# A change to a kernel

A Trainium2 kernel in raw Bass for eight cores. Each change is traced through the code before it is run; then its result is given, and at the end why.

## The inputs

From the reference program:

~~~python
kernel_name = 'mk_recurrent_d1_jaxref_4096_84cf19'
def setup_inputs(seed: int = 0):
    np.random.seed(seed)
    _w = jnp.asarray
    def _L0_attn_setup():
        import math
        import jax, jax.numpy as jnp
        import numpy as np
        NUM_HEADS = 32
        HIDDEN = 4096
        HEAD_DIM = HIDDEN // NUM_HEADS
        NEG_INF = -1e+30
        def _alibi_slopes(n: int) -> jnp.ndarray:
            cp2 = 2 ** math.floor(math.log2(n))
            base = 2.0 ** (-2.0 ** (-(math.log2(cp2) - 3)))
            slopes = base ** np.arange(1, cp2 + 1, dtype=np.float64)
            if cp2 != n:
                extra_base = 2.0 ** (-2.0 ** (-(math.log2(2 * cp2) - 3)))
                rem = min(cp2, n - cp2)
                extra = extra_base ** np.arange(1, 1 + 2 * rem, 2, dtype=np.float64)
                slopes = np.concatenate([slopes, extra])
            return jnp.asarray(slopes, dtype=jnp.float32)
        key = jax.random.key(seed)
        k1, k2, k3 = jax.random.split(key, 3)
        B, S = (2, 2048)
        hidden_states = jax.random.normal(k1, (B, S, HIDDEN), dtype=jnp.float32)
        Wqkv = jax.random.normal(k2, (HIDDEN, NUM_HEADS * HEAD_DIM + 2 * HEAD_DIM), dtype=jnp.float32) * 0.02
        Wo = jax.random.normal(k3, (HIDDEN, HIDDEN), dtype=jnp.float32) * 0.02
        return {'hidden_states': hidden_states, 'Wqkv': Wqkv, 'Wo': Wo}
    _L0_attn_in = _L0_attn_setup()
    def _L0_ffn_setup():
        import jax, jax.numpy as jnp
        import numpy as np
        HIDDEN = 4096
        INTER = 11008
        SPARSITY = 0.5
        def _ternary_weight(key, out_dim, in_dim, sparsity):
            k_mask, k_sign = jax.random.split(key)
            nonzero = jax.random.bernoulli(k_mask, 1.0 - sparsity, (out_dim, in_dim))
            sign = jnp.where(jax.random.bernoulli(k_sign, 0.5, (out_dim, in_dim)), 1.0, -1.0)
            return (nonzero * sign).astype(jnp.float32)
        key = jax.random.key(seed)
        kx, kg, ku, kd, ksg, ksu, ksd = jax.random.split(key, 7)
        x = jax.random.normal(kx, (4, 2048, HIDDEN), dtype=jnp.float32)
        Wg = _ternary_weight(kg, INTER, HIDDEN, SPARSITY)
        Wu = _ternary_weight(ku, INTER, HIDDEN, SPARSITY)
        Wd = _ternary_weight(kd, HIDDEN, INTER, SPARSITY)
        ag = jax.random.uniform(ksg, (INTER,), dtype=jnp.float32, minval=0.5, maxval=1.5) / np.sqrt(HIDDEN)
        au = jax.random.uniform(ksu, (INTER,), dtype=jnp.float32, minval=0.5, maxval=1.5) / np.sqrt(HIDDEN)
        ad = jax.random.uniform(ksd, (HIDDEN,), dtype=jnp.float32, minval=0.5, maxval=1.5) / np.sqrt(INTER)
        return {'x': x, 'Wg': Wg, 'Wu': Wu, 'Wd': Wd, 'ag': ag, 'au': au, 'ad': ad}
    _L0_ffn_in = _L0_ffn_setup()
    _d = {
        "L0_attn_hidden_states": _L0_attn_in["hidden_states"],
        "L0_attn_Wqkv": _L0_attn_in["Wqkv"],
        "L0_attn_Wo": _L0_attn_in["Wo"],
        "L0_ffn_Wg": _L0_ffn_in["Wg"],
        "L0_ffn_Wu": _L0_ffn_in["Wu"],
        "L0_ffn_Wd": _L0_ffn_in["Wd"],
        "L0_ffn_ag": _L0_ffn_in["ag"],
        "L0_ffn_au": _L0_ffn_in["au"],
        "L0_ffn_ad": _L0_ffn_in["ad"],
    }
    _x0 = _d["L0_attn_hidden_states"]
    _d["L0_attn_hidden_states"] = jax.random.normal(jax.random.fold_in(jax.random.key(seed), 1), (2, 4096, 4096), dtype=_x0.dtype)
    del _x0
    return _d
~~~

## The kernel

This version passes the check below. Parts that the changes do not touch are left out, as marked.

~~~python
import math
from contextlib import ExitStack
import numpy as np
import concourse.bass as bass
import concourse.mybir as mybir
from concourse.bass_utils import run_bass_kernel_spmd
F32 = mybir.dt.float32
BF16 = mybir.dt.bfloat16
AF = mybir.ActivationFunctionType
ALU = mybir.AluOpType
AX = mybir.AxisListType
B, S, HID, NH, DH, INTER = 2, 4096, 4096, 32, 128, 11008
HC = HID // 128
IC = INTER // 128
NBLK = S // 128
OWN = 32
TQ = NBLK * OWN
OTH = 128 - OWN
SCALE = 1.0 / math.sqrt(DH)
EPS = 1e-5
NEG = -1e30
NU = 2 * NH
SLOTS = 32
LAG = 4
RING = 4
TAIL = 5
def _alibi_slopes(n=NH):
    cp2 = 2 ** math.floor(math.log2(n))
    base = 2.0 ** (-(2.0 ** (-(math.log2(cp2) - 3))))
    slopes = base ** np.arange(1, cp2 + 1, dtype=np.float64)
    if cp2 != n:
        extra_base = 2.0 ** (-(2.0 ** (-(math.log2(2 * cp2) - 3))))
        rem = min(cp2, n - cp2)
        extra = extra_base ** np.arange(1, 1 + 2 * rem, 2, dtype=np.float64)
        slopes = np.concatenate([slopes, extra])
    return slopes.astype(np.float64)
SLOPES = _alibi_slopes()
NCH = (16, 32)
def width(half, c):
    return 512 - 32 * (c - 16 * half) if c >= 16 * half else 512
UOFF = ([], [])
UTOT = []
for _h in (0, 1):
    _o = 0
    for _c in range(NCH[_h]):
        UOFF[_h].append(_o)
        _o += width(_h, _c)
    UTOT.append(_o)
def cum(n):
    return 48 * (n // 2) + 16 * (n % 2)
def slot_chunk(n, t):
    if n < 0 or n >= NU:
        return None
    if n % 2 == 1:
        return t
    return t // 2 if t % 2 == 0 else None
M = {}
_c = 16512
def _put(name, nbytes):
    global _c
    M[name] = _c
    _c = (_c + nbytes + 31) // 32 * 32
_put("ones_bf", 256); _put("I_bf", 256); _put("idf", 512)
_put("ag_t", 344); _put("au_t", 344); _put("ad_t", 128)
_put("kpos", 128); _put("skp", 256); _put("mask", 128)
_put("bst", 384); _put("mv", 16); _put("varp", 8); _put("lcol", 8); _put("rstd", 8)
_put("mx", 16); _put("mhi", 8); _put("mlo", 8)
assert _c <= 19840, _c
M["xn"] = 19840
M["ktsb"] = 85376
M["vk"] = 93568
M["u0"] = 101760
M["u1"] = 119168
# ... lines 74 to 76 left out
M["rz"] = 181632
M["at"] = 183680
M["wring"] = 185728
M["sgs"] = 218496
M["hst"] = 222592
M["xtile"] = 101760
M["xntok"] = 134528
M["vT"] = 150912
M["wkv"] = 159104
M["xcv"] = 175488
assert M["xcv"] + 49152 <= 229344
M["atT"] = 101760
M["wo"] = 167296
M["sst"] = 183680
M["hA"] = 19840
M["hB"] = 191872
M["hC"] = 101760
# ... lines 94 to 96 left out
M["xE"] = 187776
assert M["xE"] + 4096 <= 191872 and M["hB"] + 18 * 2048 <= 229344
WDP = ((0, 22), (22, 44), (44, 65), (65, 86))
HLOADS = [("hA", 0, 10), ("hA", 10, 20), ("hA", 20, 30), ("hA", 30, 40),
          ("hB", 40, 49), ("hB", 49, 58),
          ("hC", 58, 67), ("hC", 67, 76), ("hC", 76, 86)]
S_BK = (4, 5)
PV_BK, RS_BK = 6, 7
def main_items():
    ffn = [(kind, ic) for ic in range(IC) for kind in ("g", "u")]
    items, done = [("q", 0)], 0
    total = len(ffn) + NH - 1 - TAIL
    for h in range(1, NH):
        upto = int(total * (2 * h - 1) / (NU + 1) - h) // 2 * 2
        items += ffn[done:upto] + [("q", h)]
        done = upto
    return items + ffn[done:]
ITEMS = main_items()
NPAIR = 32 * len(ITEMS)
def schedule():
    ev = [("ln", 0)]
    for i in range(32):
        if i + 1 < 32:
            ev.append(("ln", i + 1))
        ev.append(("nm", i))
        for g in range(8):
            ev.append(("tr", i, g))
        if i in (3, 7):
            ev.append(("kv", i // 4))
        if i >= 8 and (i - 8) % 3 == 2:
            ev.append(("kv", 2 + (i - 8) // 3))
    for q in range(8):
        ev.append(("vt", q))
    pos, released = 0, 0
    def main(upto):
        nonlocal pos
        if upto > pos:
            ev.append(("m", pos, upto))
            pos = upto
    def release():
        nonlocal released
        while released < pos // 32:
            ev.append(("rel", released))
            released += 1
    main(32)
    release()
    bound = 12
    total = NPAIR - 32 - 32 * TAIL
    for n in range(NU + 1):
        base = 32 + total * n // (NU + 1)
        share = 32 + total * (n + 1) // (NU + 1) - base - bound
        load = []
        for t in range(SLOTS):
            w = 300
            for m in (n - 1, n):
                c = slot_chunk(m, t)
                w += 0 if c is None else width(m % 2, c)
            load.append(w)
        acc = 0
        for t in range(SLOTS):
            ev.append(("pair", n, t))
            release()
            acc += load[t]
            main(base + share * acc // sum(load))
        main(base + share + 8)
        ev.append(("top", n))
        release()
        main(base + share + bound)
        ev.append(("spread", n))
    while pos < NPAIR:
        main(min(NPAIR, (pos // 32 + 1) * 32))
        release()
    return ev
def build_nc():
    nc = bass.Bass("TRN2", target_bir_lowering=False)
    def din(name, shape):
        return nc.dram_tensor(name, shape, F32, kind="ExternalInput").ap()
# ... lines 174 to 188 left out
    outT = nc.dram_tensor("outT", [HC, 128, TQ], F32, kind="ExternalOutput").ap()
    h_d = nc.dram_tensor("h_d", [IC, 128, TQ], BF16, kind="Internal").ap()
    at_d = nc.dram_tensor("at_d", [NH, 128, TQ], BF16, kind="Internal").ap()
    s_d = nc.dram_tensor("s_d", [HC, 128, TQ], F32, kind="Internal").ap()
    def sb(name, shape, dt, at=None, off=0):
        return nc.alloc_sbuf_tensor_at(name, shape, dt, offset=M[at or name] + off).ap()
    ones_bf = sb("ones_bf", [128, 128], BF16)
    I_bf = sb("I_bf", [128, 128], BF16)
# ... lines 197 to 203 left out
    bst = sb("bst", [128, 2, 48], F32)
    mv = sb("mv", [128, 2, 2], F32)
    varp = sb("varp", [128, 2, 1], F32)
    lcol = sb("lcol", [128, 2, 1], F32)
# ... lines 208 to 210 left out
    mlo = sb("mlo", [128, 4], BF16)
    xn = sb("xn", [128, HC, TQ], BF16)
    ktsb = sb("ktsb", [128, S], BF16)
    vk = sb("vk", [128, NBLK, 128], BF16)
    ub = [sb("u0", [128, UTOT[0]], F32), sb("u1", [128, UTOT[1]], F32)]
    pb = [sb("p0", [128, 2 * UTOT[0]], BF16, at="u0"),
          sb("p1", [128, 2 * UTOT[1]], BF16, at="u1")]
    acc = sb("acc", [128, 2, 512], F32)
    mb = sb("mb", [128, 2, 512], F32)
    qt = sb("qt", [128, 2, TQ], BF16)
    rz = sb("rz", [128, 512], F32)
    at = sb("at", [128, 2, 512], BF16)
    wring = sb("wring", [128, RING, HC, 128], BF16)
    sgs = sb("sgs", [128, 2, 512], F32)
    hst = sb("hst", [128, 2, TQ], BF16)
    xtile = sb("xtile", [128, 2, HID], F32)
    xntok = sb("xntok", [128, 2, HID], BF16)
    vT = sb("vT", [128, S], BF16)
    wkv = sb("wkv", [128, 2, HC, 128], BF16)
    xcv = [sb(f"xcv{i}", [128, HC, 384], BF16, at="xcv", off=i * 24576) for i in (0, 1)]
    atT = sb("atT", [128, NH, TQ], BF16)
    wo = sb("wo", [128, 2, HC, 128], BF16)
    sst = sb("sst", [128, 2, TQ], F32)
    hreg = {"hA": (sb("hA", [128, 40, TQ], BF16), 0),
            "hB": (sb("hB", [128, 18, TQ], BF16), 40),
            "hC": (sb("hC", [128, 28, TQ], BF16), 58)}
# ... lines 237 to 240 left out
    def hview(ic, half):
        reg = "hA" if ic < 40 else "hB" if ic < 58 else "hC"
        t, o = hreg[reg]
        return t[:, ic - o, 512 * half:512 * half + 512]
    ktv = ktsb.rearrange("d (j r) -> d j r", r=128)
    vTv = vT.rearrange("d (j r) -> d j r", r=128)
    P = nc.alloc_psum_tensor("P", [128, 8, 512], F32).ap()
    est = ExitStack()
    SM = {}
    names = ["c0", "c1", "c2", "c3", "c4", "c5", "c6", "c7", "ones",
             "x0", "x1", "bs", "mvs", "stat", "ln", "rstd", "xn", "trp", "trev", "wkv", "kv",
             "kve", "vtp", "vte",
             "qt", "skp", "s", "u", "mk", "ac", "acc", "tm", "mxr", "mh", "mx",
             "mbp", "mbe", "w", "p", "pv", "rs", "rz", "at", "atd0", "atd1",
             "w0", "w1", "w2", "w3", "fm", "sil", "h", "hd0", "hd1",
             "atl", "wo0", "wo1", "om", "oa", "ob", "sd0", "sd1",
             "wd0", "wd1", "wd2", "wd3", "ea", "dm", "gE", "gs", "o", "sl0", "sl1",
             "xl0", "xl1", "out0", "out1"]
    names += [f"hl{j}" for j in range(len(HLOADS))]
    for s_ in names:
        SM[s_] = est.enter_context(nc.semaphore("s_" + s_))
    sched = schedule()
    with nc.Block() as block:
        @block.sync
        def _(q):
            consts = ((idf, ident), (ag_t, agd), (au_t, aud), (ad_t, addv), (kpos, kposd),
                      (mask, maskd))
            for j, (dst, src) in enumerate(consts):
                q.dma_start(dst[:], src[:, :]).then_inc(SM[f"c{j}"], 16)
            for i in range(32):
                if i >= 2:
                    q.wait_ge(SM["xn"], i - 1)
                src = (x_own[i * 128:(i + 1) * 128, :] if i < 8
                       else x_oth[(i - 8) * 128:(i - 7) * 128, :])
                q.dma_start(xtile[:, i % 2, :], src).then_inc(SM[f"x{i % 2}"], 16)
            def at_store(m):
                q.wait_ge(SM["at"], m + 1)
                q.dma_start(at_d[m // 2, :, 512 * (m % 2):512 * (m % 2) + 512], at[:, m % 2, :]
                            ).then_inc(SM[f"atd{m % 2}"], 16)
                if m == NU - 1:
                    q.wait_ge(SM["atd0"], 16 * NH)
                    q.wait_ge(SM["atd1"], 16 * NH)
                    q.wait_ge(SM["pv"], cum(NU))
                    q.wait_ge(SM["rs"], NU)
                    for j in range(8):
                        q.dma_start(atT[:, 4 * j:4 * j + 4, :],
                                    at_d[4 * j:4 * j + 4, :, :].rearrange("h d t -> d h t")
                                    ).then_inc(SM["atl"], 16)
            def h_store(ic):
                q.wait_ge(SM["h"], ic + 1)
                q.dma_start(h_d[ic, :, :], hst[:, ic % 2, :]).then_inc(SM[f"hd{ic % 2}"], 16)
            for ev in sched:
                if ev[0] == "spread" and ev[1] >= 1:
                    at_store(ev[1] - 1)
                elif ev[0] == "rel" and ITEMS[ev[1]][0] == "u":
                    h_store(ITEMS[ev[1]][1])
            q.wait_ge(SM["hd0"], 16 * 43)
            q.wait_ge(SM["hd1"], 16 * 43)
            q.wait_ge(SM["fm"], len(ITEMS))
            for j, (reg, lo, hi) in enumerate(HLOADS[:6]):
                t, o = hreg[reg]
                q.dma_start(t[:, lo - o:hi - o, :],
                            h_d[lo:hi, :, :].rearrange("c p t -> p c t")
                            ).then_inc(SM[f"hl{j}"], 16)
            for oc in range(HC):
                q.wait_ge(SM["oa"], oc + 1)
                q.wait_ge(SM["ob"], oc + 1)
                q.dma_start(s_d[oc, :, :], sst[:, oc % 2, :]).then_inc(SM[f"sd{oc % 2}"], 16)
            for j, (reg, lo, hi) in enumerate(HLOADS):
                if j >= 6:
                    t, o = hreg[reg]
                    q.dma_start(t[:, lo - o:hi - o, :],
                                h_d[lo:hi, :, :].rearrange("c p t -> p c t")
                                ).then_inc(SM[f"hl{j}"], 16)
            q.wait_ge(SM["sd0"], 16 * 16)
# ... lines 316 to 329 left out
                                ).then_inc(SM[f"xl{half}"], 16)
            q.wait_ge(SM["out0"], 16 * HC)
            q.wait_ge(SM["out1"], 16 * HC)
        @block.gpsimd
        def _(g):
            g.dma_start(I_bf[:], ident[:, :]).then_inc(SM["c6"], 16)
            for f in range(2):
                g.dma_start(wkv[:, f, :, :], wkv4[f, :, :, :]).then_inc(SM["wkv"], 16)
            g.wait_ge(SM["vte"], 8)
            g.wait_ge(SM["kv"], 20)
            for k, (kind, idx) in enumerate(ITEMS):
                if k >= RING:
                    g.wait_ge(SM["fm"], k - RING + 1)
                src = {"q": wq4, "g": wg4, "u": wu4}[kind][idx, :, :, :]
                g.dma_start(wring[:, k % RING, :, :], src).then_inc(SM[f"w{k % RING}"], 16)
            g.wait_ge(SM["at"], NU)
            for oc in range(HC):
                if oc >= 2:
                    g.wait_ge(SM["om"], oc - 1)
                g.dma_start(wo[:, oc % 2, :, :], wo4[oc, :, :, :]
                            ).then_inc(SM[f"wo{oc % 2}"], 16)
            g.wait_ge(SM["om"], HC)
            for oc in range(HC):
                for pc, (lo, hi) in enumerate(WDP):
                    if oc >= 1:
                        g.wait_ge(SM["dm"], 4 * (oc - 1) + pc + 1)
                    g.dma_start(wd[:, pc, 0:hi - lo, :], wd4[oc, :, lo:hi, :]
                                ).then_inc(SM[f"wd{pc}"], 16)
        @block.tensor
        def _(t):
# ... lines 360 to 362 left out
            def tr(i, g):
                k = 8 * i + g
                t.wait_ge(SM["xn"], i + 1)
                if k >= 2:
                    t.wait_ge(SM["trev"], k - 1)
                for c in range(4):
                    cc = 4 * g + c
                    ins = t.matmul(P[:, S_BK[k % 2], c * 128:(c + 1) * 128],
                                   xntok[:, i % 2, cc * 128:(cc + 1) * 128], I_bf[:],
                                   start=True, stop=True)
                ins.then_inc(SM["trp"], 1)
            def kv(x):
                t.wait_ge(SM["wkv"], 32)
                t.wait_ge(SM["trev"], 32 * (x + 1) if x < 2 else 64 + 24 * (x - 1))
                if x >= 1:
                    t.wait_ge(SM["kve"], 2 * x)
                for f in range(2):
                    for cc in range(HC):
                        if x < 2:
                            out = P[:, (PV_BK, RS_BK)[f], :]
                            rhs = xn[:, cc, 512 * x:512 * x + 512]
                        else:
                            out = P[:, (PV_BK, RS_BK)[f], 0:384]
                            rhs = xcv[x % 2][:, cc, :]
                        ins = t.matmul(out, wkv[:, f, cc, :], rhs,
                                       start=(cc == 0), stop=(cc == HC - 1))
                    ins.then_inc(SM["kv"], 1)
            def vt(q):
                t.wait_ge(SM["kve"], 20)
                if q >= 2:
                    t.wait_ge(SM["vte"], q - 1)
                else:
                    t.wait_ge(SM["trev"], 256)
                for c in range(4):
                    j = 4 * q + c
                    ins = t.matmul(P[:, S_BK[q % 2], c * 128:(c + 1) * 128],
                                   vT[:, j * 128:(j + 1) * 128], I_bf[:], start=True, stop=True)
                ins.then_inc(SM["vtp"], 1)
            def main(lo, hi):
                for p in range(lo, hi):
                    k, cc = p // 32, p % 32
                    st = 2 * (k % 2)
                    if cc == 0:
                        t.wait_ge(SM[f"w{k % RING}"], 16 * (k // RING + 1))
                        if k >= 2:
                            kind, idx = ITEMS[k - 2]
                            t.wait_ge(SM[{"q": "qt", "g": "sil", "u": "h"}[kind]], idx + 1)
                    for half in range(2):
                        ins = t.matmul(P[:, st + half, :], wring[:, k % RING, cc, :],
                                       xn[:, cc, 512 * half:512 * half + 512],
                                       start=(cc == 0), stop=(cc == HC - 1))
                    if cc == HC - 1:
                        ins.then_inc(SM["fm"], 1)
            def score(n, c):
                h, half = n // 2, n % 2
                k = cum(n) + c
                N = width(half, c)
                if c == 0:
                    t.wait_ge(SM["qt"], h + 1)
                    if n == 0:
                        t.wait_ge(SM["vte"], 8)
                    else:
                        t.wait_ge(SM["mxr"], n)
                elif c == 1 and n >= 1:
                    t.wait_ge(SM["mbe"], n)
                if k >= 2:
                    t.wait_ge(SM["u"], k - 1)
                t.matmul(P[:, S_BK[k % 2], 0:N], ktsb[:, c * 128:(c + 1) * 128],
                         qt[:, h % 2, 512 * half + 512 - N:512 * half + 512],
                         start=True, stop=True).then_inc(SM["s"], 1)
            def weigh(n, c):
                half = n % 2
                k = cum(n) + c
                N = width(half, c)
                first, last_c = c == 0, c == NCH[half] - 1
                t.wait_ge(SM["p"], k + 1)
                if first and n >= 1:
                    t.wait_ge(SM["at"], n)
                pr = pb[half][:, 2 * UOFF[half][c]:2 * UOFF[half][c] + N]
                t.matmul(P[:, PV_BK, 512 - N:512], vk[:, c, :], pr, start=first, stop=last_c
                         ).then_inc(SM["pv"], 1)
            def row_sums(n):
                half = n % 2
                if n >= 1:
                    t.wait_ge(SM["rz"], n)
                for c in range(NCH[half]):
                    N = width(half, c)
                    o = 2 * UOFF[half][c]
                    ins = t.matmul(P[:, RS_BK, 512 - N:512], ones_bf[:], pb[half][:, o:o + N],
                                   start=(c == 0), stop=(c == NCH[half] - 1))
                ins.then_inc(SM["rs"], 1)
            def top(n):
                t.wait_ge(SM["acc"], n + 1)
                t.wait_ge(SM["u"], cum(n + 1))
                for b in range(4):
                    ins = t.transpose(P[:, S_BK[0], b * 128:(b + 1) * 128],
                                      acc[:, n % 2, b * 128:(b + 1) * 128], idf[:])
                ins.then_inc(SM["tm"], 1)
            def spread(n):
                t.wait_ge(SM["mx"], n + 1)
                for b in range(4):
                    o = P[:, S_BK[1], b * 128:(b + 1) * 128]
                    t.matmul(o, mhi[:, b:b + 1].to_broadcast([128, 128]), I_bf[:],
                             start=True, stop=False)
                    ins = t.matmul(o, mlo[:, b:b + 1].to_broadcast([128, 128]), I_bf[:],
                                   start=False, stop=True)
                ins.then_inc(SM["mbp"], 1)
            def pair(n, s_):
                c = slot_chunk(n, s_)
                if c is not None:
                    score(n, c)
                if n >= 1 and s_ >= LAG:
                    c = slot_chunk(n - 1, s_ - LAG)
                    if c is not None:
                        weigh(n - 1, c)
            def flush(n):
                for s_ in range(SLOTS - LAG, SLOTS):
                    c = slot_chunk(n, s_)
                    if c is not None:
                        weigh(n, c)
            for ev in sched:
                if ev[0] == "tr":
                    tr(ev[1], ev[2])
                elif ev[0] == "kv":
                    kv(ev[1])
                elif ev[0] == "vt":
                    vt(ev[1])
                elif ev[0] == "m":
                    main(ev[1], ev[2])
                elif ev[0] == "pair":
                    pair(ev[1], ev[2])
                elif ev[0] == "top":
                    if ev[1] < NU:
                        top(ev[1])
                    if ev[1] >= 1:
                        flush(ev[1] - 1)
                        row_sums(ev[1] - 1)
                elif ev[0] == "spread" and ev[1] < NU:
                    spread(ev[1])
            t.wait_ge(SM["atl"], 16 * 8)
            t.wait_ge(SM["h"], IC)
            t.wait_ge(SM["sil"], IC)
            for oc in range(HC):
                t.wait_ge(SM[f"wo{oc % 2}"], 16 * (oc // 2 + 1))
                if oc >= 4:
                    t.wait_ge(SM["oa"], oc - 3)
                    t.wait_ge(SM["ob"], oc - 3)
                for cc in range(NH):
                    for half in range(2):
                        ins = t.matmul(P[:, (2 * oc + half) % 8, :], wo[:, oc % 2, cc, :],
                                       atT[:, cc, 512 * half:512 * half + 512],
                                       start=(cc == 0), stop=(cc == NH - 1))
                ins.then_inc(SM["om"], 1)
            t.wait_ge(SM["oa"], HC)
            t.wait_ge(SM["ob"], HC)
            first_ic = {lo: j for j, (_, lo, _) in enumerate(HLOADS)}
            for oc in range(HC):
                if oc >= 4:
                    t.wait_ge(SM["gE"], 2 * oc - 6)
                for pc, (lo, hi) in enumerate(WDP):
                    t.wait_ge(SM[f"wd{pc}"], 16 * (oc + 1))
                    for ic in range(lo, hi):
                        if oc == 0 and ic in first_ic:
                            t.wait_ge(SM[f"hl{first_ic[ic]}"], 16)
                        for half in range(2):
                            ins = t.matmul(P[:, 2 * (oc % 4) + half, :], wd[:, pc, ic - lo, :],
                                           hview(ic, half), start=(ic == 0), stop=(ic == IC - 1))
                            if ic == IC - 1 and half == 0:
                                ins.then_inc(SM["ea"], 1)
                    ins.then_inc(SM["dm"], 1)
        @block.vector
        def _(v):
# ... lines 535 to 538 left out
            nac = [0]
            def ln(i):
                v.wait_ge(SM[f"x{i % 2}"], 16 * (i // 2 + 1))
                for j in range(8):
                    ins = v.bn_stats(bst[:, i % 2, j * 6:(j + 1) * 6],
                                     xtile[:, i % 2, j * 512:(j + 1) * 512])
                ins.then_inc(SM["bs"], 1)
                v.wait_ge(SM["bs"], i + 1)
                v.bn_aggr(mv[:, i % 2, :], bst[:, i % 2, :]).then_inc(SM["mvs"], 1)
                v.wait_ge(SM["mvs"], i + 1)
                v.tensor_scalar_add(varp[:, i % 2, :], mv[:, i % 2, 1:2], EPS
                                    ).then_inc(SM["stat"], 1)
            def nm(i):
                v.wait_ge(SM["rstd"], i + 1)
                if i >= 2:
                    v.wait_ge(SM["trp"], 8 * (i - 1))
                v.tensor_scalar(xntok[:, i % 2, :], xtile[:, i % 2, :], mv[:, i % 2, 0:1],
                                rstd[:, i % 2, 0:1], ALU.subtract, ALU.mult
                                ).then_inc(SM["xn"], 1)
            def head_bias(h):
                v.tensor_scalar(skp[:, h % 2, :], kpos[:], float(SLOPES[h]), None, ALU.mult
                                ).then_inc(SM["skp"], 1)
            def shift(n, c):
                half = n % 2
                N = width(half, c)
                o = UOFF[half][c]
                if c == 0:
                    v.wait_ge(SM["mbe"], n + 1)
                    v.wait_ge(SM["ac"], cum(n + 1))
                v.tensor_tensor(ub[half][:, o:o + N], ub[half][:, o:o + N],
                                mb[:, n % 2, 512 - N:512], ALU.subtract).then_inc(SM["w"], 1)
            def greatest(n, c):
                half = n % 2
                N = width(half, c)
                o = UOFF[half][c]
                v.wait_ge(SM["u"], cum(n) + c + 1)
                if c >= 16 * half:
                    v.tensor_tensor(ub[half][:, o:o + OWN], ub[half][:, o:o + OWN], mask[:],
                                    ALU.add).then_inc(SM["mk"], 1)
                    nmk[0] += 1
# ... lines 579 to 583 left out
                else:
                    v.wait_ge(SM["ac"], nac[0])
                    ins = v.tensor_tensor(acc[:, n % 2, 512 - N:512],
                                          acc[:, n % 2, 512 - N:512], ub[half][:, o:o + N],
                                          ALU.max)
                ins.then_inc(SM["ac"], 1)
                nac[0] += 1
                if c == NCH[half] - 1:
                    v.wait_ge(SM["ac"], nac[0])
                    v.nop().then_inc(SM["acc"], 1)
            def pair(n, s_):
                if n < NU and s_ == 0 and n % 2 == 0 and n // 2 + 1 < NH:
                    head_bias(n // 2 + 1)
                if n >= 1:
                    c = slot_chunk(n - 1, s_)
                    if c is not None:
                        shift(n - 1, c)
                c = slot_chunk(n, s_)
                if c is not None:
                    greatest(n, c)
            def top(n):
                v.wait_ge(SM["tm"], n + 1)
                if n >= 1:
                    v.wait_ge(SM["mbp"], n)
                v.tensor_reduce(mx[:], P[:, S_BK[0], :].rearrange("p (b k) -> p b k", k=128),
                                AX.X, ALU.max).then_inc(SM["mxr"], 1)
                v.wait_ge(SM["mxr"], n + 1)
                v.tensor_copy(mhi[:], mx[:]).then_inc(SM["mh"], 1)
                v.wait_ge(SM["mh"], n + 1)
                v.tensor_tensor(mlo[:], mx[:], mhi[:], ALU.subtract).then_inc(SM["mx"], 1)
            def norm(m):
                v.wait_ge(SM["rs"], m + 1)
                v.reciprocal(rz[:], P[:, RS_BK, :]).then_inc(SM["rz"], 1)
                v.wait_ge(SM["rz"], m + 1)
                v.wait_ge(SM["pv"], cum(m + 1))
                if m >= 2:
                    v.wait_ge(SM[f"atd{m % 2}"], 16 * (m // 2))
                v.tensor_tensor(at[:, m % 2, :], P[:, PV_BK, :], rz[:], ALU.mult
                                ).then_inc(SM["at"], 1)
            def ffn(k, ic):
                st = 2 * (k % 2)
                v.wait_ge(SM["fm"], k + 1)
                v.wait_ge(SM["sil"], ic + 1)
                if ic >= 2:
                    v.wait_ge(SM[f"hd{ic % 2}"], 16 * (ic // 2))
                v.scalar_tensor_tensor(hst[:, ic % 2, :].rearrange("p (b k) -> p b k", k=512),
                                       P[:, st:st + 2, :], au_t[:, ic:ic + 1],
                                       sgs[:, :, :], ALU.mult, ALU.mult
                                       ).then_inc(SM["h"], 1)
# ... lines 633 to 665 left out
        def _(s):
            s.wait_ge(SM["c1"], 16)
            s.wait_ge(SM["c3"], 16)
            def ln(i):
                s.wait_ge(SM["stat"], i + 1)
                s.activation(lcol[:, i % 2, :], varp[:, i % 2, :], AF.Ln).then_inc(SM["ln"], 1)
                s.wait_ge(SM["ln"], i + 1)
                if i >= 2:
                    s.wait_ge(SM["xn"], i - 1)
                s.activation(rstd[:, i % 2, :], lcol[:, i % 2, :], AF.Exp, scale=-0.5
                             ).then_inc(SM["rstd"], 1)
            def tr(i, g):
                k = 8 * i + g
                s.wait_ge(SM["trp"], k + 1)
                if i < 8:
                    dst = xn[:, 4 * g:4 * g + 4, i * 128:(i + 1) * 128]
                else:
                    x, j = (i - 8) // 3, (i - 8) % 3
                    if x >= 2 and j == 0 and g == 0:
                        s.wait_ge(SM["kv"], 2 * (x + 1))
                    dst = xcv[x % 2][:, 4 * g:4 * g + 4, j * 128:(j + 1) * 128]
                s.activation(dst, P[:, S_BK[k % 2], :].rearrange("p (c t) -> p c t", t=128),
                             AF.Copy).then_inc(SM["trev"], 1)
            def kv(x):
                for f, dst in ((0, ktv), (1, vTv)):
                    s.wait_ge(SM["kv"], 2 * x + f + 1)
                    bk = (PV_BK, RS_BK)[f]
                    if x < 2:
                        d = dst[:, 16 * x:16 * x + 16, 0:OWN]
                        src = P[:, bk, :].rearrange("d (j r) -> d j r", r=OWN)
                    else:
                        d = dst[:, 4 * (x - 2):4 * (x - 2) + 4, OWN:128]
                        src = P[:, bk, 0:384].rearrange("d (j r) -> d j r", r=OTH)
                    s.activation(d, src, AF.Copy).then_inc(SM["kve"], 1)
            def vt(q):
                s.wait_ge(SM["vtp"], q + 1)
                s.activation(vk[:, 4 * q:4 * q + 4, :],
                             P[:, S_BK[q % 2], :].rearrange("p (c d) -> p c d", d=128),
                             AF.Copy).then_inc(SM["vte"], 1)
            def qt_out(k, h):
                s.wait_ge(SM["fm"], k + 1)
                if h >= 2:
                    s.wait_ge(SM["s"], 48 * (h - 1))
                s.activation(qt[:, h % 2, :].rearrange("p (b k) -> p b k", k=512),
                             P[:, 2 * (k % 2):2 * (k % 2) + 2, :], AF.Copy,
                             scale=SCALE).then_inc(SM["qt"], 1)
            def biased(n, c):
                h, half = n // 2, n % 2
                k = cum(n) + c
                N = width(half, c)
# ... lines 716 to 719 left out
                if n >= 2:
                    s.wait_ge(SM["pv"], cum(n - 2) + c + 1)
                    if c == 0:
                        s.wait_ge(SM["rs"], n - 1)
                s.activation(ub[half][:, o:o + N], P[:, S_BK[k % 2], 0:N], AF.Identity,
                             bias=skp[:, h % 2, c:c + 1]).then_inc(SM["u"], 1)
            def expo(n, c):
                half = n % 2
                N = width(half, c)
                o = UOFF[half][c]
                s.wait_ge(SM["w"], cum(n) + c + 1)
                s.activation(pb[half][:, 2 * o:2 * o + N], ub[half][:, o:o + N], AF.Exp
                             ).then_inc(SM["p"], 1)
            def pair(n, s_):
                c = slot_chunk(n, s_)
                if c is not None:
                    biased(n, c)
                if n >= 1:
                    c = slot_chunk(n - 1, s_)
                    if c is not None:
                        expo(n - 1, c)
            def spread(n):
                s.wait_ge(SM["mbp"], n + 1)
                s.activation(mb[:, n % 2, :], P[:, S_BK[1], :], AF.Copy).then_inc(SM["mbe"], 1)
            def ffn(k, ic):
                st = 2 * (k % 2)
                s.wait_ge(SM["fm"], k + 1)
                if ic >= 1:
                    s.wait_ge(SM["h"], ic)
                s.activation(sgs[:, :, :], P[:, st:st + 2, :], AF.Silu,
                             scale=ag_t[:, ic:ic + 1]).then_inc(SM["sil"], 1)
            for ev in sched:
                if ev[0] == "ln":
                    ln(ev[1])
                elif ev[0] == "tr":
                    tr(ev[1], ev[2])
                elif ev[0] == "kv":
                    kv(ev[1])
                elif ev[0] == "vt":
                    vt(ev[1])
                elif ev[0] == "pair":
                    pair(ev[1], ev[2])
                elif ev[0] == "spread" and ev[1] < NU:
                    spread(ev[1])
                elif ev[0] == "rel" and ITEMS[ev[1]][0] == "q":
                    qt_out(ev[1], ITEMS[ev[1]][1])
                elif ev[0] == "rel" and ITEMS[ev[1]][0] == "g":
                    ffn(ev[1], ITEMS[ev[1]][1])
            for oc in range(HC):
                s.wait_ge(SM["om"], oc + 1)
                if oc >= 2:
                    s.wait_ge(SM[f"sd{oc % 2}"], 16 * (oc // 2))
                s.activation(sst[:, oc % 2, 0:512], P[:, (2 * oc) % 8, :], AF.Copy
                             ).then_inc(SM["oa"], 1)
            for e in range(2 * HC):
                oc, half = e // 2, e % 2
                if half == 0:
                    s.wait_ge(SM["ea"], oc + 1)
                else:
                    s.wait_ge(SM["dm"], 4 * oc + 4)
                if e >= 1:
# ... lines 781 to 788 left out
def _rows(c):
    b, p = c // 4, c % 4
    blk = 128 * np.arange(NBLK)[:, None]
    own = blk + OWN * p + np.arange(OWN)[None, :]
    rest = np.concatenate([np.arange(OWN * p), np.arange(OWN * (p + 1), 128)])
    return b, own.reshape(-1), (blk + rest[None, :]).reshape(-1)
# ... lines 795 to 801 left out
    def lay(a):
        return np.ascontiguousarray(a)
# ... lines 804 to 830 left out
def _unstage(c, oT):
    b, own, _ = _rows(c)
    return oT.reshape(HID, TQ).T, b, own
def kernel(**inputs):
    in_maps = _stage(inputs)
    nc = build_nc()
    res = run_bass_kernel_spmd(nc, in_maps, core_ids=list(range(8)))
    y = np.empty((B, S, HID), np.float32)
    for c in range(8):
        rows, b, own = _unstage(c, res.results[c]["outT"])
        y[b, own] = rows
    return y
~~~

## The check

Each version is built for the chip and then run in the instruction-level simulator with its race detector on. The run must end, and the outputs must be finite and agree with the reference within bounds. A version can fail by a data race, a semaphore race, a deadlock, NaN or inf, wrong values, a read of memory that it has not written, or a refusal by the build. The simulator fills memory that was never written with NaN and refuses most reads of bytes that still belong to an earlier tile.

## Change 1, to the kernel above

~~~diff
--- before.py
+++ after.py
@@ -24,6 +24,8 @@
 LAG = 4
 RING = 4
 TAIL = 5
+FIRST = 18
+LNM = 22
 def _alibi_slopes(n=NH):
     cp2 = 2 ** math.floor(math.log2(n))
     base = 2.0 ** (-(2.0 ** (-(math.log2(cp2) - 3))))
@@ -81,10 +83,10 @@
 M["hst"] = 222592
 M["xtile"] = 101760
 M["xntok"] = 134528
-M["vT"] = 150912
-M["wkv"] = 159104
-M["xcv"] = 175488
-assert M["xcv"] + 49152 <= 229344
+M["vT"] = 142720
+M["wkv"] = 150912
+M["xcv"] = 167296
+assert M["xcv"] + 16384 <= M["at"]
 M["atT"] = 101760
 M["wo"] = 167296
 M["sst"] = 183680
@@ -104,30 +106,33 @@
 PV_BK, RS_BK = 6, 7
 def main_items():
     ffn = [(kind, ic) for ic in range(IC) for kind in ("g", "u")]
-    items, done = [("q", 0)], 0
-    total = len(ffn) + NH - 1 - TAIL
+    items, done = ffn[:FIRST] + [("q", 0)], FIRST
+    start = 32 * (FIRST + 1)
+    total = 32 * (len(ffn) + NH - TAIL) - start
     for h in range(1, NH):
-        upto = int(total * (2 * h - 1) / (NU + 1) - h) // 2 * 2
+        at = start + total * (2 * h - 1) // (NU + 1)
+        upto = (at // 32 - 1 - h) // 2 * 2
         items += ffn[done:upto] + [("q", h)]
         done = upto
     return items + ffn[done:]
 ITEMS = main_items()
 NPAIR = 32 * len(ITEMS)
+def other_runs(x):
+    runs, o = [], 256 * x
+    while o < 256 * (x + 1):
+        blk, r = o // OTH, o % OTH
+        n = min(OTH - r, 256 * (x + 1) - o)
+        whole = (256 * (x + 1) - o) // OTH
+        if r == 0 and whole > 1:
+            runs.append((o - 256 * x, whole * OTH, blk, 0, whole))
+            o += whole * OTH
+        else:
+            runs.append((o - 256 * x, n, blk, r, 1))
+            o += n
+    return runs
 def schedule():
     ev = [("ln", 0)]
-    for i in range(32):
-        if i + 1 < 32:
-            ev.append(("ln", i + 1))
-        ev.append(("nm", i))
-        for g in range(8):
-            ev.append(("tr", i, g))
-        if i in (3, 7):
-            ev.append(("kv", i // 4))
-        if i >= 8 and (i - 8) % 3 == 2:
-            ev.append(("kv", 2 + (i - 8) // 3))
-    for q in range(8):
-        ev.append(("vt", q))
-    pos, released = 0, 0
+    pos, released = 64, 0
     def main(upto):
         nonlocal pos
         if upto > pos:
@@ -138,13 +143,35 @@
         while released < pos // 32:
             ev.append(("rel", released))
             released += 1
-    main(32)
+    for i in range(8):
+        if i + 1 < 8:
+            ev.append(("ln", i + 1))
+        ev.append(("nm", i))
+        if i >= 4:
+            ev.append(("mh", (i - 4) // 2, 0, 16 * (i % 2), 16 * (i % 2) + 16))
+        for g in range(8):
+            ev.append(("tr", i, g))
+        if i in (3, 7):
+            ev.append(("kv", i // 4))
+    ev.append(("mh", 0, 1, 0, 32))
+    ev.append(("mh", 1, 1, 0, 32))
+    for i in range(8, 32):
+        ev.append(("ln", i))
+        ev.append(("nm", i))
+        ev.append(("tt", i))
+        release()
+        main(pos + LNM)
+        if i % 2 == 1:
+            ev.append(("kv", 2 + (i - 8) // 2))
+    ev.append(("vt",))
+    main(32 * (FIRST + 1))
     release()
     bound = 12
-    total = NPAIR - 32 - 32 * TAIL
+    start = pos
+    total = NPAIR - start - 32 * TAIL
     for n in range(NU + 1):
-        base = 32 + total * n // (NU + 1)
-        share = 32 + total * (n + 1) // (NU + 1) - base - bound
+        base = start + total * n // (NU + 1)
+        share = start + total * (n + 1) // (NU + 1) - base - bound
         load = []
         for t in range(SLOTS):
             w = 300
@@ -224,10 +251,10 @@
     sgs = sb("sgs", [128, 2, 512], F32)
     hst = sb("hst", [128, 2, TQ], BF16)
     xtile = sb("xtile", [128, 2, HID], F32)
-    xntok = sb("xntok", [128, 2, HID], BF16)
+    xntok = sb("xntok", [128, HID], BF16)
     vT = sb("vT", [128, S], BF16)
     wkv = sb("wkv", [128, 2, HC, 128], BF16)
-    xcv = [sb(f"xcv{i}", [128, HC, 384], BF16, at="xcv", off=i * 24576) for i in (0, 1)]
+    xcv = sb("xcv", [128, HC, 256], BF16)
     atT = sb("atT", [128, NH, TQ], BF16)
     wo = sb("wo", [128, 2, HC, 128], BF16)
     sst = sb("sst", [128, 2, TQ], F32)
@@ -249,7 +276,7 @@
     SM = {}
     names = ["c0", "c1", "c2", "c3", "c4", "c5", "c6", "c7", "ones",
              "x0", "x1", "bs", "mvs", "stat", "ln", "rstd", "xn", "trp", "trev", "wkv", "kv",
-             "kve", "vtp", "vte",
+             "kve", "tt", "vtt",
              "qt", "skp", "s", "u", "mk", "ac", "acc", "tm", "mxr", "mh", "mx",
              "mbp", "mbe", "w", "p", "pv", "rs", "rz", "at", "atd0", "atd1",
              "w0", "w1", "w2", "w3", "fm", "sil", "h", "hd0", "hd1",
@@ -333,10 +360,9 @@
         @block.gpsimd
         def _(g):
             g.dma_start(I_bf[:], ident[:, :]).then_inc(SM["c6"], 16)
+            g.wait_ge(SM["x1"], 16)
             for f in range(2):
                 g.dma_start(wkv[:, f, :, :], wkv4[f, :, :, :]).then_inc(SM["wkv"], 16)
-            g.wait_ge(SM["vte"], 8)
-            g.wait_ge(SM["kv"], 20)
             for k, (kind, idx) in enumerate(ITEMS):
                 if k >= RING:
                     g.wait_ge(SM["fm"], k - RING + 1)
@@ -368,12 +394,15 @@
                 for c in range(4):
                     cc = 4 * g + c
                     ins = t.matmul(P[:, S_BK[k % 2], c * 128:(c + 1) * 128],
-                                   xntok[:, i % 2, cc * 128:(cc + 1) * 128], I_bf[:],
+                                   xntok[:, cc * 128:(cc + 1) * 128], I_bf[:],
                                    start=True, stop=True)
                 ins.then_inc(SM["trp"], 1)
             def kv(x):
                 t.wait_ge(SM["wkv"], 32)
-                t.wait_ge(SM["trev"], 32 * (x + 1) if x < 2 else 64 + 24 * (x - 1))
+                if x < 2:
+                    t.wait_ge(SM["trev"], 32 * (x + 1))
+                else:
+                    t.wait_ge(SM["tt"], 16 * 2 * (x - 1))
                 if x >= 1:
                     t.wait_ge(SM["kve"], 2 * x)
                 for f in range(2):
@@ -382,22 +411,21 @@
                             out = P[:, (PV_BK, RS_BK)[f], :]
                             rhs = xn[:, cc, 512 * x:512 * x + 512]
                         else:
-                            out = P[:, (PV_BK, RS_BK)[f], 0:384]
-                            rhs = xcv[x % 2][:, cc, :]
+                            out = P[:, (PV_BK, RS_BK)[f], 0:256]
+                            rhs = xcv[:, cc, :]
                         ins = t.matmul(out, wkv[:, f, cc, :], rhs,
                                        start=(cc == 0), stop=(cc == HC - 1))
                     ins.then_inc(SM["kv"], 1)
-            def vt(q):
-                t.wait_ge(SM["kve"], 20)
-                if q >= 2:
-                    t.wait_ge(SM["vte"], q - 1)
-                else:
-                    t.wait_ge(SM["trev"], 256)
-                for c in range(4):
-                    j = 4 * q + c
-                    ins = t.matmul(P[:, S_BK[q % 2], c * 128:(c + 1) * 128],
-                                   vT[:, j * 128:(j + 1) * 128], I_bf[:], start=True, stop=True)
-                ins.then_inc(SM["vtp"], 1)
+            def main_half(k, half, lo, hi):
+                if lo == 0:
+                    t.wait_ge(SM[f"w{k % RING}"], 16)
+                    t.wait_ge(SM["trev"], 32 * (half + 1))
+                for cc in range(lo, hi):
+                    ins = t.matmul(P[:, 2 * k + half, :], wring[:, k, cc, :],
+                                   xn[:, cc, 512 * half:512 * half + 512],
+                                   start=(cc == 0), stop=(cc == HC - 1))
+                if half == 1 and hi == HC:
+                    ins.then_inc(SM["fm"], 1)
             def main(lo, hi):
                 for p in range(lo, hi):
                     k, cc = p // 32, p % 32
@@ -420,7 +448,7 @@
                 if c == 0:
                     t.wait_ge(SM["qt"], h + 1)
                     if n == 0:
-                        t.wait_ge(SM["vte"], 8)
+                        t.wait_ge(SM["vtt"], 16)
                     else:
                         t.wait_ge(SM["mxr"], n)
                 elif c == 1 and n >= 1:
@@ -485,8 +513,8 @@
                     tr(ev[1], ev[2])
                 elif ev[0] == "kv":
                     kv(ev[1])
-                elif ev[0] == "vt":
-                    vt(ev[1])
+                elif ev[0] == "mh":
+                    main_half(*ev[1:])
                 elif ev[0] == "m":
                     main(ev[1], ev[2])
                 elif ev[0] == "pair":
@@ -550,9 +578,11 @@
                                     ).then_inc(SM["stat"], 1)
             def nm(i):
                 v.wait_ge(SM["rstd"], i + 1)
-                if i >= 2:
-                    v.wait_ge(SM["trp"], 8 * (i - 1))
-                v.tensor_scalar(xntok[:, i % 2, :], xtile[:, i % 2, :], mv[:, i % 2, 0:1],
+                if 1 <= i <= 8:
+                    v.wait_ge(SM["trp"], 8 * i)
+                elif i > 8:
+                    v.wait_ge(SM["tt"], 16 * (i - 8))
+                v.tensor_scalar(xntok[:], xtile[:, i % 2, :], mv[:, i % 2, 0:1],
                                 rstd[:, i % 2, 0:1], ALU.subtract, ALU.mult
                                 ).then_inc(SM["xn"], 1)
             def head_bias(h):
@@ -677,15 +707,16 @@
             def tr(i, g):
                 k = 8 * i + g
                 s.wait_ge(SM["trp"], k + 1)
-                if i < 8:
-                    dst = xn[:, 4 * g:4 * g + 4, i * 128:(i + 1) * 128]
-                else:
-                    x, j = (i - 8) // 3, (i - 8) % 3
-                    if x >= 2 and j == 0 and g == 0:
-                        s.wait_ge(SM["kv"], 2 * (x + 1))
-                    dst = xcv[x % 2][:, 4 * g:4 * g + 4, j * 128:(j + 1) * 128]
-                s.activation(dst, P[:, S_BK[k % 2], :].rearrange("p (c t) -> p c t", t=128),
+                s.activation(xn[:, 4 * g:4 * g + 4, i * 128:(i + 1) * 128],
+                             P[:, S_BK[k % 2], :].rearrange("p (c t) -> p c t", t=128),
                              AF.Copy).then_inc(SM["trev"], 1)
+            def tt(i):
+                x = (i - 8) // 2
+                s.wait_ge(SM["xn"], i + 1)
+                if x >= 1:
+                    s.wait_ge(SM["kv"], 2 * (x + 2))
+                s.dma_start_transpose(xcv[:, :, 128 * (i % 2):128 * (i % 2) + 128], xntok[:]
+                                      ).then_inc(SM["tt"], 16)
             def kv(x):
                 for f, dst in ((0, ktv), (1, vTv)):
                     s.wait_ge(SM["kv"], 2 * x + f + 1)
@@ -693,15 +724,16 @@
                     if x < 2:
                         d = dst[:, 16 * x:16 * x + 16, 0:OWN]
                         src = P[:, bk, :].rearrange("d (j r) -> d j r", r=OWN)
+                        ins = s.activation(d, src, AF.Copy)
                     else:
-                        d = dst[:, 4 * (x - 2):4 * (x - 2) + 4, OWN:128]
-                        src = P[:, bk, 0:384].rearrange("d (j r) -> d j r", r=OTH)
-                    s.activation(d, src, AF.Copy).then_inc(SM["kve"], 1)
-            def vt(q):
-                s.wait_ge(SM["vtp"], q + 1)
-                s.activation(vk[:, 4 * q:4 * q + 4, :],
-                             P[:, S_BK[q % 2], :].rearrange("p (c d) -> p c d", d=128),
-                             AF.Copy).then_inc(SM["vte"], 1)
+                        for first, n, blk, r, nb in other_runs(x - 2):
+                            d = dst[:, blk:blk + nb, OWN + r:OWN + r + n // nb]
+                            src = P[:, bk, first:first + n].rearrange("d (j r) -> d j r", j=nb)
+                            ins = s.activation(d, src, AF.Copy)
+                    ins.then_inc(SM["kve"], 1)
+            def vt():
+                s.wait_ge(SM["kve"], 28)
+                s.dma_start_transpose(vk[:], vT[:]).then_inc(SM["vtt"], 16)
             def qt_out(k, h):
                 s.wait_ge(SM["fm"], k + 1)
                 if h >= 2:
@@ -755,8 +787,10 @@
                     tr(ev[1], ev[2])
                 elif ev[0] == "kv":
                     kv(ev[1])
+                elif ev[0] == "tt":
+                    tt(ev[1])
                 elif ev[0] == "vt":
-                    vt(ev[1])
+                    vt()
                 elif ev[0] == "pair":
                     pair(ev[1], ev[2])
                 elif ev[0] == "spread" and ev[1] < NU:
~~~

### Trace

1. Hunks in order.
 - Constants FIRST = 18 and LNM = 22 are added.
 - vT, wkv and xcv move to 142720, 150912 and 167296.
 - `main_items` puts nine g/u pairs before ("q", 0); `other_runs` is new.
 - `schedule` splits the layer norm phase. Blocks 0-7 get "tr" and "mh" events. Blocks 8-31 get "ln", "nm", "tt", `release()`, `main(pos + LNM)` and "kv". One "vt" follows.
 - xntok becomes one buffer and xcv one [128, 32, 256] buffer. Semaphores vtp/vte give way to tt/vtt.
 - gpsimd loses its vte/kv waits and gains an x1 wait.
 - Tensor: new kv waits, `main_half` (banks 0-3), vtt in `score`.
 - Vector: `nm` waits change.
 - Scalar: `tt` and `vt` become DMA transposes, and the kv evacuation is split into runs.
 - The sync block has no hunk.

2. Space. xtile ends at 101760 + 32768 = 134528, xntok at 142720, vT at 150912, wkv at 167296, xcv at 183680, which equals M["at"]. wring starts at 185728, sgs at 218496 and hst at 222592, so nothing that runs early overlaps the prologue. u1 spans 12544 floats, 119168 to 169344. Then acc, mb and qt (12 KiB in all) fill up to rz at 181632, if lines 74 to 76 hold them in that order. qt then lies on xcv. `qt_out` for item 18 waits fm >= 19, and that matmul follows kv(13) in program order on TensorE. The Trainium skill states that matmuls complete in program order, so the last xcv read is over by then.

3. Removed waits. `g.wait_ge(SM["vte"], 8)` and the kv wait kept wring off the old xcv, which reached 224640. The new xcv ends below wring, so they are not needed. The new x1 >= 16 wait cannot be met by a mix of two loads: load 3 needs xn >= 2, which follows the vector's x1 >= 16.

4. Single xntok. nm(1) waits trp >= 8, nm(8) waits trp >= 64, nm(9) waits tt >= 16, nm(31) waits tt >= 368. Each covers the previous block's reads. tt(9) waits xn >= 10, which follows tt >= 16, so only one transpose of this stream is in flight and the shared tt semaphore stays unambiguous.

5. xcv reuse. tt(10), x = 1, waits kv >= 6, that is kv(0), kv(1), kv(2). tt(30), x = 11, waits kv >= 26, through kv(12). kv(2) waits tt >= 32 and kv(13) waits 384 = 24 x 16. There are 14 kv calls, giving kve = 28, which `vt` awaits. Counts agree.

6. Transpose operands. The dtype is bf16, there are 128 partitions, the destination is SBUF and the issuer is ScalarE, so the listed constraints hold. Only ACT transposes, so there is no second transposing stream. How the builder maps the 3-D output is not shown.

7. `other_runs`: x = 0 gives (0, 192, blk 0, r 0, nb 2) and (192, 64, blk 2, r 0, 1). x = 1 gives 32 columns at blk 2 r 64, two whole blocks from 3, then 32 at blk 5. Each run's n // nb fits OWN + r up to 128.

8. `main_half`: i = 4 and 5 run item 0 half 0, i = 6 and 7 item 1 half 0, after trev >= 32. The second halves wait trev >= 64. Banks 0 to 3 are distinct from 4-7. fm becomes 1, then 2.

9. Loop of blocks 8-31. pos starts at 64 and becomes 86, 108, 130, 152, 174, 196 after i = 8 to 13, and 592 after i = 31, then 608. Each main crosses at most one item boundary, with a release before it. Do "rel" events now reach an engine at a point where their waits cannot be met?

10. ITEMS[5] is ("u", 2). It is released at i = 14, when 196 // 32 = 6. The vector's `ffn(5, 2)` has `if ic >= 2: v.wait_ge(SM[f"hd{ic % 2}"], 16 * (ic // 2))`, so hd0 >= 16. hd0 comes only from `h_store(0)` on the sync queue.

11. The sync program is unchanged: `for i in range(32): if i >= 2: q.wait_ge(SM["xn"], i - 1)` issues all 32 x loads first, and only afterwards does `for ev in sched` reach `h_store`. So h_store(0) is issued after load 31, which waits xn >= 30. In the old schedule every release followed the whole layer norm phase, so this order was harmless.

12. With the vector taking its events in schedule order, nm(14) has given xn = 15 and the vector then stands at hd0 >= 16. Sync has issued loads up to 16 (xn >= 15) and stands at load 17, xn >= 16. Vector needs sync's h_store(0), while sync needs nm(15) from the vector. Neither can advance.

13. The vector's dispatch loop is left out. Does the cycle depend on it? TensorE's `main` at item 7, pair 224, waits h >= 3 through `ITEMS[k - 2]` = ("u", 2). That falls in the main at i = 15 (218 to 240), before kv(5). Without h = 3, kv(5) never runs, tt(16) waits kv >= 12 and nm(17) waits tt >= 144. xn therefore cannot reach 30, h_store(0) is still never issued, and ffn(5, 2) still cannot pass. Postponing ffn would not escape it.

14. Remaining places. In the ACT kv evacuation, only the last run increments kve. ScalarE's queue is strict FIFO in the Trainium skill, so the earlier runs come first. `main_items` for h = 1: at = 696 and upto = 18, so ("q", 1) follows directly. `biased`, `greatest` and `_stage` are partly unseen and come later, or are unaffected.

15. Weighing. No race was found ahead of block 14, and the transposes look legal. The cycle of steps 10 to 13 rests on printed waits and holds on every schedule: the hst store sits behind x loads that need the vector, which is waiting for that store. The forecast is a hang in the layer norm phase, with a builder objection to the transposes the lesser possibility.

Verdict before the run: it deadlocks (chance of passing: 4 in 100).

### Result

The version deadlocked.

~~~text
DeadlockException: Deadlock detected!
simulate(): machine quiescent with 5 timeline(s) still parked — deadlock:
  Core 0: SP waits for DVE, DVE waits for SP.
  Core 0: SP is stuck at I-131 (EventSemaphore, just before kernel.py:302): s_xn (Sem116) is 15 and must be >= 16. DVE I-33457 (TensorScalarPtr, kernel.py:585) would add 1, but comes 17 instructions after I-33440, where DVE is stuck; 16 more instructions would add to it.
  Core 0: DVE is stuck at I-33440 (EventSemaphore, just before kernel.py:659): s_hd0 (Sem152) is 0 and must be >= 16. SP I-162 (DMACopy, kernel.py:318) would add 16, but comes 31 instructions after I-131, where SP is stuck; 42 more instructions would add to it.
  Core 0: PL is stuck at I-927 (EventSemaphore, just before kernel.py:370): s_fm (Sem149) is 7 and must be >= 8. PE I-2948 (Matmult, kernel.py:439) would add 1, but comes 131 instructions after I-2817, where PE is stuck; 196 more instructions would add to it.
  Core 0: PE is stuck at I-2817 (EventSemaphore, just before kernel.py:439): s_h (Sem151) is 2 and must be >= 3. DVE I-33441 (TensorScalarPtr, kernel.py:659) would add 1, but comes 1 instruction after I-33440, where DVE is stuck; 83 more instructions would add to it.
  Core 0: ACT is stuck at I-44090 (EventSemaphore, just before kernel.py:701): s_stat (Sem113) is 15 and must be >= 16. DVE I-33454 (TensorScalarPtr, kernel.py:577) would add 1, but comes 14 instructions after I-33440, where DVE is stuck; 16 more instructions would add to it.
~~~

## Trying a fix

Steps 11 and 12 found this. SP waits for s_xn 16 at load 17, DVE for s_hd0 16 in `ffn(5, 2)`; the store sits behind the loads. The repair must issue each x load at its place in `sched`, so that `h_store(0)` precedes load 11.

~~~diff
--- before.py
+++ after.py
@@ -295,5 +295,5 @@
             for j, (dst, src) in enumerate(consts):
                 q.dma_start(dst[:], src[:, :]).then_inc(SM[f"c{j}"], 16)
-            for i in range(32):
+            def x_load(i):
                 if i >= 2:
                     q.wait_ge(SM["xn"], i - 1)
@@ -317,6 +317,10 @@
                 q.wait_ge(SM["h"], ic + 1)
                 q.dma_start(h_d[ic, :, :], hst[:, ic % 2, :]).then_inc(SM[f"hd{ic % 2}"], 16)
+            x_load(0)
+            x_load(1)
             for ev in sched:
-                if ev[0] == "spread" and ev[1] >= 1:
+                if ev[0] == "nm" and ev[1] + 2 < 32:
+                    x_load(ev[1] + 2)
+                elif ev[0] == "spread" and ev[1] >= 1:
                     at_store(ev[1] - 1)
                 elif ev[0] == "rel" and ITEMS[ev[1]][0] == "u":
~~~

Load i + 2 is issued at ("nm", i) and waits only for that event's xn; ln(i + 2) comes later. Each h_store waits for the h of its own release, so every wait points backward in `sched`. All 32 loads remain and no address moves. The risk is a fault hidden after block 14: the layout produced by the vT transpose, a race over reused space, or a left-out line. The recounted waits and spaces make a pass likely. Chance of passing: 85 in 100.

The patched version passed the check.

The run confirms that the cycle is gone and that no fault it hid fails the check; the patched version was not run on a chip. The patch cures the fault. It gives up x loads independent of the stores: a load now stands behind the `h` waits of earlier stores. "The repair must issue each x load at its place in `sched`" is too strong: this cycle needs only `h_store(0)` ahead of load 17. The later `h` stores of the phase need the same care, because `ffn` for each `ic` from 2 on waits for the store of `ic - 2`.

## Why change 1 failed

The rule comes from the code and the message: a wait holds everything behind it in its engine's program, so two waits in two programs must not each stand ahead of what the other waits for. Before the change every release followed the whole layer norm phase, so the load loop was harmless. Each engine having its own instruction stream, synchronised only through semaphores, a chip would hang too.

The trace in hindsight. The forecast was right, by the real cause. Steps 10 to 12 decided it. Step 13's pair 224 and h >= 3 match PE's stall, and the message's vector stall settles the left-out dispatch loop that steps 12 and 13 left open.

Step 2 is incomplete rather than wrong on qt: it rests on left-out lines 74 to 76 and says so.

Step 9 holds: `release()` comes before `main`, so an item ending in that main is released only at the next block. Item 5 therefore falls to block 14, since pos is 196 after block 13.

Step 10 is false in "hd0 comes only from `h_store(0)`": every even h store raises hd0, and the message counts 42 more such instructions. The conclusion stands, because `h_store(2)` waits h >= 3, which only the stalled `ffn(5, 2)` would give.

The patched version's pass settles step 6's doubt about the transposes for the build and simulator only.

To carry over. When work is moved earlier so that two phases overlap, compare the issue order on every engine's program, including an unchanged DMA queue: a store that the moved work needs must not sit behind a load whose wait is met only by something which that work's engine does after the moved work. In the patched version load 10 still waits for `xn` from the vector ahead of `h_store(0)`, and that is safe because `nm(8)` comes before the work that needs the store.
